# A change to a kernel

A Trainium2 kernel in raw Bass. Each change is traced through the code before it is run; then its result is given, and at the end why.

## The inputs

The reference program's inputs, by name, type and shape:

~~~text
L0_attn_x: float32 [4, 512, 1024]
L0_attn_Wq: float32 [4096, 1024]
L0_attn_Wk: float32 [1024, 1024]
L0_attn_Wv: float32 [1024, 1024]
L0_attn_Wo: float32 [1024, 4096]
L0_attn_q_norm_w: float32 [128]
L0_attn_k_norm_w: float32 [128]
L0_ffn_lora_A: float32 [8, 16, 1024]
L0_ffn_lora_B: float32 [8, 1024, 16]
L0_ffn_W: float32 [1024, 1024]
L0_ffn_bias: float32 [1024]
L0_ffn_lora_weights: float32 [8]
~~~

## The kernel

This version passes the check below. Parts that the changes do not touch are left out, as marked.

~~~python
from contextlib import ExitStack
import concourse.bass as bass
from concourse import mybir
ALU = mybir.AluOpType
ACT = mybir.ActivationFunctionType
F32 = mybir.dt.float32
F32R = mybir.dt.float32r
P = 128
BATCH, S, D = 4, 512, 1024
H, HKV, HD = 32, 8, 128
G = H // HKV
NT = S // P
NK = D // P
TILE = 1024
PW = P * NT * (NT + 1) // 2
# ... lines 16 to 21 left out
HALF = 448
COL = {"q0": 0, "q1": 128, "k": 256, "gate": 384, "q2": 512, "q3": 640, "v": 768}
NP = 7
HW = 2 * NP
P1, P2, P6, P7, P4, P5, P3 = range(NP)
UNIT = [(P1, P2), (P6, P7), (P4,), (P5, P3)]
FRESH = (P1, P6, P4, P5)
CHAINED = {P2: P1, P7: P6, P3: P5}
FILLS = [P1, P2, P7, P4, P6, P5, P3]
# ... lines 31 to 36 stand in the diff
    b, g = divmod(n, HKV)
    if b + 1 == BATCH:
        return []
    at = {(6, 3): range(0, 4), (7, 0): range(4, 10), (7, 1): range(10, 14)}
    return [("x", b + 1, f) for f in at.get((g, j), ())]
# ... lines 42 to 66 left out
TURNS = turn_order()
TR = {key: i for i, key in enumerate(TURNS)}
LO = {key: i for i, key in enumerate(k for k in TURNS if k[0] != "z")}
PROJS = proj_order()
PJ = {key: i for i, key in enumerate(PROJS)}
def u_count(n, p, t):
    return HW * n + 2 * p + t + 1
# ... lines 74 to 77 left out
def build_layer(nc, x_tok, x_first, xT, wa, wo, wT, lora_a, lora_bt, lw, ffn_b, qw, kw, rel, slopes,
                ident, outT):
    with ExitStack() as ctx:
        def sb(name, shape, dt=F32):
            return ctx.enter_context(nc.sbuf_tensor(name, shape, dt))
        def ps(name):
            return ctx.enter_context(nc.psum_tensor(name, [P, 512], F32))
        def sem(name):
            return ctx.enter_context(nc.semaphore(name))
# ... lines 87 to 89 left out
        gate_dram = nc.dram_tensor("gate_dram", [2 * NK, P, S], F32).ap()
        xtok = sb("xtok", [P, NT, D])
        xh, xl = sb("xh", [P, NP, 4, 256], F32R), sb("xl", [P, NP, 4, 256], F32R)
        acc = sb("acc", [P, NK, S])
        wh, wl = sb("wh", [P, 4, 2, HALF], F32R), sb("wl", [P, 4, 2, HALF], F32R)
        wb_hi, wb_lo = sb("wb_hi", [P, 2, TILE], F32R), sb("wb_lo", [P, 2, TILE], F32R)
        raw = sb("raw", [P, NT, 2 * HALF])
# ... lines 97 to 108 stand in the diff
        fb, lw_sb = sb("fb", [P, NK]), sb("lw_sb", [P, 1])
        junk = sb("junk", [P, 2, 3, HD])
        ss, rinv, tmp, lnv = (sb(n, [P, 20]) for n in ("ss", "rinv", "tmp", "lnv"))
        var_x, rinv_x, tmp_x, lnv_x, shift_x = (
            sb(n, [P, NT]) for n in ("var_x", "rinv_x", "tmp_x", "lnv_x", "shift_x"))
        negmax, rowsum, rs_inv = (sb(n, [P, NT]) for n in ("negmax", "rowsum", "rs_inv"))
        bn = sb("bn", [P, NT, 12])
        mv = sb("mv", [P, NT, 2])
        proj_ps = [ps("proj0"), ps("proj1")]
        sc_ps = [ps("sc0"), ps("sc1")]
        tr_ps = [ps("tr0"), ps("tr1"), ps("tr2")]
# ... lines 120 to 131 stand in the diff
        b_in = [sem("b_in0"), sem("b_in1")]
        gate_out = sem("gate_out")
        fin_in = [sem(f"fin_in{i}") for i in range(4)]
        res_out = [sem(f"res_out{i}") for i in range(4)]
        u_done, w_half = sem("u_done"), sem("w_half")
        out_done, s_done, tr_done, pv_done, weff_done = (
# ... lines 138 to 143 stand in the diff
        w_ready, wb_ready, bias_ready, v_ready = (
            sem(n) for n in ("w_ready", "wb_ready", "bias_ready", "v_ready"))
        sum_ready, slope_ready, lora_ready, fin_done = (
            sem(n) for n in ("sum_ready", "slope_ready", "lora_ready", "fin_done"))
        u_dve, scored, rs_ready, prob_ready, tr_free, ot_free, out_free = (
            sem(n) for n in ("u_dve", "scored", "rs_ready", "prob_ready", "tr_free", "ot_free", "out_free"))
        newton, k_ready, q_ready = sem("newton"), sem("k_ready"), sem("q_ready")
        gate_step, gate_ready = sem("gate_step"), sem("gate_ready")
        qkw_step, qkw_ready, lora_scaled, weff_ready = (
            sem(n) for n in ("qkw_step", "qkw_ready", "lora_scaled", "weff_ready"))
        ln_stat, ln_newton, ln_ready, ln_var = (
            sem(n) for n in ("ln_stat", "ln_newton", "ln_ready", "ln_var"))
        fin_step = sem("fin_step")
        prep_t = [sem("prep_t0"), sem("prep_t1")]
        passed = sem("passed")
        CONSTS = 3
        def flat(t, f32=False):
            ap = t[:]
            if len(ap.shape) == 3:
                ap = ap.rearrange("p a n -> p (a n)")
# ... lines 164 to 177 stand in the diff
            if b + 1 == BATCH and c >= 4:
                if c == 7:
                    return e_buf[:], z_buf[:]
                place = flat(raw)[:, (c - 4) * 1024:(c - 4) * 1024 + 1024]
            else:
                place = xtok[:, c % 4, :]
            return place[:, 0:S], place[:, S:2 * S]
# ... lines 185 to 195 left out
        def _(sp):
            def load_w(w):
                if w >= HW * NG:
                    return
                n, at = divmod(w, HW)
                p, h = divmod(at, 2)
                if w >= 4:
                    n_old, at_old = divmod(w - 4, HW)
                    if h == 0:
                        sp.wait_ge(w_half, NP * n_old + at_old // 2 + 1)
                    else:
                        sp.wait_ge(u_done, u_count(n_old, at_old // 2, 1))
                if n < HKV:
                    if p in (P1, P2, P3):
                        sp.wait_ge(prep_bst[h], 32 * (n + 1))
                    else:
                        sp.wait_ge(prep_tst[h], 16 * (n + 1))
                sp.dma_start(w_slot(wl, w, True), wu[(n % HKV * 2 + h) * NP + KEPT.index(p)]
                             ).then_inc(w_in[w % 4], 16)
            def load_product(n, p):
                for h in range(2):
                    load_w(HW * n + 2 * p + h)
# ... lines 218 to 228 left out
            def load_weights(g, h):
                for a in range(2):
                    for tile, src, at, width, c in ((2, 0, 0, 256, 0), (0, 0, 256, 128, 0),
                                                    (0, 128, 320, 128, 1), (4, 0, 64, 256, 1)):
                        rows = wa[g * 6 + tile + a].rearrange("p (k n) -> p k n", k=4)
                        sp.dma_start(prep_tile(g, h, a, c)[:, :, at:at + width],
                                     rows[:, 2 * h:2 * h + 2, src:src + width]
                                     ).then_inc(prep_in[h], 16)
            def load_gate_weights(g, h):
                for a in range(2):
                    rows = weff[g].rearrange("p (k n) -> p k n", k=NK)
                    k = 4 * a + 2 * h
                    sp.dma_start(prep_tile(g, h, a, 0)[:, :, 384:448], rows[:, k:k + 2, 0:64]
                                 ).then_inc(prep_in[h], 16)
# ... lines 243 to 270 stand in the diff
                sp.dma_start(gate_dram[b % 2 * NK + g], z_buf[:]).then_inc(gate_out, 16)
            def load_result(b, half):
                if half == 0 and b + 1 < BATCH:
                    sp.wait_ge(tr_done, TR["x", b + 1, 2 * NP - 1] + 1)
                sp.wait_ge(gate_out, 16 * (HKV * b + 4 * half + 4))
                for c in range(4 * half, 4 * half + 4):
                    x, gate = result_slots(b, c)
                    if b + 1 < BATCH or half == 0:
                        need(sp, res_out[c % 4], 16 * (2 * b + half))
                    sp.dma_start(x, xT[b * NK + c]).then_inc(fin_in[c % 4], 16)
                    sp.dma_start(gate, gate_dram[b % 2 * NK + c]).then_inc(fin_in[c % 4], 16)
            def store_result(b, half):
# ... lines 283 to 336 stand in the diff
                        sp.wait_ge(prep_tst[h], 16 * HKV)
                else:
                    for i in range(4):
                        sp.wait_ge(res_out[i], 16 * 2 * (b - 1))
                sp.dma_start(xtok[:], x_tok[b - 1]).then_inc(x_in, 16)
            def step(n, j):
# ... lines 343 to 347 left out
                if j == 0:
# ... lines 349 to 354 left out
                    if new is not None:
                        sp.wait_ge(prep_tst[1], 16 * new)
# ... lines 357 to 367 left out
                if j == 2:
# ... lines 369 to 373 left out
                    if new is not None:
                        sp.wait_ge(prep_tst[0], 16 * (new + 1))
# ... lines 376 to 389 left out
            for n in range(NG):
                for j in range(G):
                    step(n, j)
            load_b(NV - 1)
            load_result(BATCH - 1, 1)
            store_result(BATCH - 1, 0)
            store_result(BATCH - 1, 1)
# ... lines 397 to 404 stand in the diff
        def _(pe):
            def three(out, hi_l, lo_l, hi_r, lo_r, first, last, onto=False):
                pe.matmul(out, hi_l, hi_r, start=first, stop=False, skip_group_check=onto)
                pe.matmul(out, hi_l, lo_r, start=False, stop=False, skip_group_check=onto)
                return pe.matmul(out, lo_l, hi_r, start=False, stop=last, skip_group_check=onto)
            def proj_bank(key):
                at = PJ[key]
                if at >= 2:
# ... lines 413 to 415 left out
                    elif old[2] == P1:
                        pe.wait_ge(u_act, u_act_count(old[1], P2, old[3]))
# ... lines 418 to 421 left out
            def turn_bank(key):
                at = TR[key]
# ... lines 424 to 430 left out
            def piece(n, p, t):
                if p in FRESH:
                    bank = proj_bank(("u", n, p, t))
                else:
                    bank = proj_ps[PJ["u", n, CHAINED[p], t] % 2]
                    if p == P2:
                        pe.wait_ge(u_act, u_act_count(n, P1, t))
                    else:
                        pe.wait_ge(u_dve, u_dve_count(n, CHAINED[p], t))
                b, g = divmod(n, HKV)
                if g == 0 and t == 0:
                    pe.wait_ge(tr_free, LO["x", b, 2 * FILLS.index(p) + 1] + 1)
                tok = slice(t * P, t * P + P)
                for h in range(2):
                    w = HW * n + 2 * p + h
                    if t == 0:
                        pe.wait_ge(w_ready, w + 1)
                    for i in range(2):
                        k = 2 * h + i
                        mm = three(bank[:, 0:HALF], xh[:, p, k, tok], xl[:, p, k, tok],
                                   wh[:, w % 4, i, :], wl[:, w % 4, i, :],
                                   p in FRESH and k == 0, k == 3, p in CHAINED)
                    if h == 0 and t == 1:
                        mm.then_inc(w_half, 1)
                mm.then_inc(u_done, 1)
            def turn_x(key):
                _, b, f = key
                p = FILLS[f // 2]
                row, col = FILL_AT[p]
                if p in FILL_SUM:
                    pe.wait_ge(sum_ready, 4 * b + FILL_SUM[p])
                else:
                    pe.wait_ge(ln_ready, 4 * b + (4 if p == P4 else 2))
                bank = turn_bank(key)
                for i in range(2):
                    for t in range(2):
                        c = col + (2 * (f % 2) + i) * P
                        mm = pe.transpose(bank[:, i * 256 + t * P:i * 256 + t * P + P],
                                          xtok[:, row + t, c:c + P], ident_sb[:])
                mm.then_inc(tr_done, 1)
            def turn_rows(key, col):
# ... lines 472 to 474 left out
                mm.then_inc(tr_done, 1)
# ... lines 476 to 481 left out
            def turn_gate(n):
                pe.wait_ge(u_dve, u_dve_count(n, P3, 1))
                turn_rows(("z", n), COL["gate"])
            def turn_probs(m, key_tiles):
                for k in key_tiles:
# ... lines 487 to 490 left out
                    mm.then_inc(tr_done, 1)
# ... lines 492 to 522 left out
            def merge_gate(half, k):
                n = half * NK + k
                need(pe, weff_ready, n - 2)
                a, o = slice(k * P, k * P + P), slice(half * 512, half * 512 + 512)
                three(merge_ps[n % 3][:], lora_a_hi[:, a], lora_a_lo[:, a], lora_b_hi[:, o],
                      lora_b_lo[:, o], True, True).then_inc(weff_done, 1)
            pe.wait_ge(ident_in, 16)
            for f in range(4):
                turn_x(("x", 0, f))
# ... lines 532 to 544 stand in the diff
            pe.wait_ge(weff_ready, 2 * NK)
            def step(n, j):
# ... lines 547 to 591 left out
            for k in range(NT):
# ... lines 593 to 595 left out
                for c in range(4):
                    out_proj(v, c)
# ... lines 598 to 607 stand in the diff
                    split_w(HW * n + 2 * p + h)
            def split_b(v):
# ... lines 610 to 612 left out
                act.activation(wb_hi[:, v % 2, :], wb_lo[:, v % 2, :].bitcast(F32), ACT.Copy
                               ).then_inc(wb_hi_done, 1)
            def take_piece(n, p, t):
                act.wait_ge(u_done, u_count(n, p, t))
                act.activation(raw[:, t + 2 if p == P1 else t, 0:HALF],
                               proj_ps[PJ["u", n, P1, t] % 2][:, 0:HALF], ACT.Copy).then_inc(u_act, 1)
            def squares(heads, row, turn):
                need(act, sq_done, turn - 1)
                for i, head in enumerate(heads):
                    at = (("q0", "q1", "k", "q2", "q3").index(head)) * 4 + row
# ... lines 623 to 625 left out
            def square_rows(n, p, t):
                if p == P2:
                    act.wait_ge(u_act, u_act_count(n, P2, t))
# ... lines 629 to 633 left out
            def rsqrt(n, part):
                at, chain = [slice(0, 12), slice(12, 20)][part], 2 * n + part
                act.wait_ge(sq_done, 4 * chain + 4)
                act.activation(lnv[:, at], ss[:, at], ACT.Ln, bias=eps_sb[:, 0:1]).then_inc(ln_done, 1)
                act.wait_ge(ln_done, chain + 1)
                act.activation(rinv[:, at], lnv[:, at], ACT.Exp, scale=-0.5).then_inc(r0_done, 1)
            def take_hi(key, dst, src=None, scale=1.0):
                act.wait_ge(tr_done, TR[key] + 1)
# ... lines 642 to 644 left out
            def x_hi(key):
                p, f = FILLS[key[2] // 2], key[2] % 2
                take_hi(key, xh[:, p, 2 * f:2 * f + 2, :].rearrange("p k n -> p (k n)"))
# ... lines 648 to 666 left out
            def head_out(m):
                act.wait_ge(pv_done, m + 1)
                act.activation(o_hi[:, m % 4 // 2, m % 2, :], ot_ps[:], ACT.Copy).then_inc(ot_hi, 1)
            def values_hi(n):
                act.wait_ge(u_dve, u_dve_count(n, P3, 1))
                act.activation(v_hi[:], raw[:, :, COL["v"]:COL["v"] + HD], ACT.Copy
                               ).then_inc(v_hi_done, 1)
            def gate_in(n):
                key, g = ("z", n), n % HKV
                act.wait_ge(tr_done, TR[key] + 1)
# ... lines 677 to 679 left out
            def gate_exp_of(n):
                act.wait_ge(z_free, n + 1)
                act.activation(e_buf[:], z_buf[:], ACT.Exp, scale=-1.0).then_inc(gate_exp, 1)
            def ln_scale(b, t):
                act.wait_ge(ln_newton, 5 * (b + 1))
                act.activation(xtok[:, t, :], xtok[:, t, :], ACT.Identity, bias=shift_x[:, t:t + 1],
                               scale=rinv_x[:, t:t + 1]).then_inc(ln_ready, 1)
            def ln_rsqrt(b):
                act.wait_ge(ln_var, b + 1)
# ... lines 689 to 717 stand in the diff
            split_product(0, P3)
            keys_hi(0)
            queries_hi(0, 0)
            for p in (P5, P3):
# ... lines 722 to 726 left out
            def step(n, j):
# ... lines 728 to 786 left out
                if j != 2:
                    split_product(*[(n + 1, P7), (n + 1, P5), None, (n + 2, P2)][j])
            for n in range(NG):
                for j in range(G):
                    step(n, j)
            head_out(NH - 1)
# ... lines 793 to 798 stand in the diff
                pool.wait_ge(w_hi_done, w + 1)
                pool.tensor_tensor(w_slot(wl, w), w_slot(wl, w, True), w_slot(wh, w), ALU.subtract
                                   ).then_inc(w_ready, 1)
            def low_product(n, p):
                for h in range(2):
                    low_w(HW * n + 2 * p + h)
            def low_b(v):
# ... lines 806 to 808 left out
                pool.tensor_tensor(wb_lo[:, v % 2, :], wb_lo[:, v % 2, :].bitcast(F32), wb_hi[:, v % 2, :],
                                   ALU.subtract).then_inc(wb_ready, 1)
# ... lines 811 to 821 left out
            def x_sum(b, what):
                r11, r12 = xtok[:, 0:2, 0:512], xtok[:, 0:2, 512:1024]
                r21, r22 = xtok[:, 2:4, 0:512], xtok[:, 2:4, 512:1024]
                if what == P7:
                    pool.wait_ge(ln_ready, 4 * b + 4)
                    pool.tensor_tensor(r21, r11, r21, ALU.subtract).then_inc(sum_ready, 1)
                if what == P6:
                    pool.wait_ge(sum_ready, 4 * b + 1)
                    pool.wait_ge(tr_done, TR["x", b, 5] + 1)
                    pool.tensor_tensor(r21, r22, r21, ALU.subtract).then_inc(sum_ready, 1)
                if what == P5:
                    pool.wait_ge(sum_ready, 4 * b + 2)
                    pool.wait_ge(tr_done, TR["x", b, 1] + 1)
                    pool.tensor_tensor(r11, r21, r11, ALU.add).then_inc(sum_ready, 1)
                if what == P3:
                    pool.wait_ge(tr_done, TR["x", b, 3] + 1)
                    pool.tensor_tensor(r12, r12, r21, ALU.subtract).then_inc(sum_ready, 1)
            def weight_sums(g, h):
                b11, b12, b21, b22 = (prep_tile(g, h, a, c) for a in range(2) for c in range(2))
                c = 4 * g
                pool.wait_ge(prep_bst[h], 32 * (g + 1))
                pool.tensor_tensor(b11, b12, b11, ALU.subtract).then_inc(prep_t[h], 1)
                pool.tensor_tensor(b12, b22, b12, ALU.subtract).then_inc(prep_t[h], 1)
                pool.wait_ge(prep_t[h], c + 1)
                pool.tensor_tensor(b22, b22, b11, ALU.subtract).then_inc(prep_t[h], 1)
                pool.wait_ge(prep_t[h], c + 3)
                pool.tensor_tensor(b21, b21, b22, ALU.subtract).then_inc(prep_t[h], 1)
            pool.wait_ge(lora_hi, 1)
            pool.tensor_tensor(lora_a_lo, lora_a_raw, lora_a_hi, ALU.subtract).then_inc(lora_ready, 1)
            pool.wait_ge(lora_hi, 2)
            pool.tensor_tensor(lora_b_lo, lora_b_raw, lora_b_hi, ALU.subtract).then_inc(lora_ready, 1)
            pool.wait_ge(const_in, 16 * CONSTS)
            for i, (width, factor) in enumerate(((4, 2.0 ** -1), (8, 2.0 ** -2), (16, 2.0 ** -4))):
                need(pool, slope_ready, i)
                pool.tensor_scalar(slope[:, width:2 * width], slope[:, 0:width], factor, None, ALU.mult
                                   ).then_inc(slope_ready, 1)
# ... lines 858 to 870 stand in the diff
                b, g = divmod(n, HKV)
                m, v = 4 * n + j, 4 * n + j - 2
# ... lines 873 to 875 left out
                if (g, j) == (6, 3) and next_x is not None and b > 0:
                    x_sum(next_x, P7)
# ... lines 878 to 894 left out
            def finish(b, half):
                for c in range(4 * half, 4 * half + 4):
                    x, gate = result_slots(b, c)
                    pool.wait_ge(fin_step, b * NK + c + 1)
# ... lines 899 to 906 left out
        def _(dve):
# ... lines 908 to 919 left out
            def ln_stats(b, tiles):
                if b > 0 and 0 in tiles:
                    dve.wait_ge(x_in, 16 * b)
                for t in tiles:
                    if b == 0:
                        dve.wait_ge(x0_in[t], 16)
                    for i in range(2):
                        ins = dve.bn_stats(bn[:, t, 6 * i:6 * i + 6], xtok[:, t, 512 * i:512 * i + 512])
                if 3 not in tiles:
                    return
                ins.then_inc(ln_stat, 1)
                wait_alone(dve, ln_stat, 2 * b + 1)
                for t in range(NT):
                    ins = dve.bn_aggr(mv[:, t, :], bn[:, t, :])
                ins.then_inc(ln_stat, 1)
                dve.wait_ge(ln_stat, 2 * b + 2)
                dve.tensor_scalar(var_x[:], mv[:, :, 1], LN_EPS, None, ALU.add).then_inc(ln_var, 1)
            def ln_factors(b):
                dve.wait_ge(ln_r0, b + 1)
                newton_step(b)
            def row_factors(n, part):
                chain = 2 * n + part
                dve.wait_ge(r0_done, chain + 1)
                at = [slice(0, 12), slice(12, 20)][part]
# ... lines 944 to 952 left out
            def scale_rows(head):
                at = (("q0", "q1", "k", "q2", "q3").index(head)) * 4
# ... lines 955 to 959 left out
            def take_lo(key, dst, hi, src=None, scale=None):
# ... lines 961 to 963 left out
                if scale is None:
                    dve.tensor_tensor(dst, bank, hi, ALU.subtract).then_inc(tr_free, 1)
                else:
                    dve.scalar_tensor_tensor(out=dst, in0=bank, scalar=scale, in1=hi, op0=ALU.mult,
                                             op1=ALU.subtract).then_inc(tr_free, 1)
            def x_lo(key):
                p, f = FILLS[key[2] // 2], key[2] % 2
                take_lo(key, xl[:, p, 2 * f:2 * f + 2, :].rearrange("p k n -> p (k n)"),
                        xh[:, p, 2 * f:2 * f + 2, :].rearrange("p k n -> p (k n)"))
# ... lines 973 to 979 left out
            def take_piece(n, p, t):
                first = p if p in FRESH else CHAINED[p]
                bank = proj_ps[PJ["u", n, first, t] % 2][:, 0:HALF]
                left, right = slice(0, HALF), slice(HALF, 2 * HALF)
                dst, src = {P6: (raw[:, t, right], raw[:, t + 2, left]),
                            P7: (raw[:, t + 2, right], raw[:, t + 2, left]),
                            P4: (raw[:, t + 2, left], raw[:, t + 2, right]),
                            P5: (raw[:, t + 2, right], raw[:, t + 2, right]),
                            P3: (raw[:, t, right], raw[:, t, right])}[p]
                dve.wait_ge(u_done, u_count(n, p, t))
                dve.tensor_tensor(dst, src, bank, ALU.add).then_inc(u_dve, 1)
# ... lines 991 to 999 left out
            def head_out(m):
                o = (slice(None), m % 4 // 2, m % 2, slice(None))
                dve.wait_ge(ot_hi, m + 1)
                dve.tensor_tensor(o_lo[o], ot_ps[:], o_hi[o], ALU.subtract).then_inc(ot_free, 1)
            def add_out(v, c):
                if not 0 <= v:
                    return
# ... lines 1007 to 1012 stand in the diff
                    dve.tensor_tensor(a, a, bank, ALU.add).then_inc(out_free, 1)
            def gate_sum(n):
                dve.wait_ge(gate_exp, n + 1)
                dve.tensor_scalar(e_buf[:], e_buf[:], 1.0, None, ALU.add).then_inc(gate_step, 1)
            def gate_inverse(n, quarter):
                e = e_buf[:, quarter * P:(quarter + 1) * P]
# ... lines 1019 to 1023 left out
            def gate_product(n):
                dve.wait_ge(gate_step, 2 * n + 2)
                dve.tensor_tensor(z_buf[:], z_buf[:], e_buf[:], ALU.mult).then_inc(gate_ready, 1)
            def result(b, c):
# ... lines 1028 to 1030 left out
                dve.tensor_tensor(gate, gate, acc[:, c, :], ALU.mult).then_inc(fin_step, 1)
            def weight_sum(g, h, p):
                b11, b12, b21, b22 = (prep_tile(g, h, a, c) for a in range(2) for c in range(2))
                if p == P5:
                    dve.wait_ge(prep_bst[h], 32 * (g + 1))
                    dve.tensor_tensor(b11, b12, b11, ALU.subtract).then_inc(prep_t[h], 1)
                if p == P7:
                    dve.tensor_tensor(b12, b22, b12, ALU.subtract).then_inc(prep_t[h], 1)
                if p == P6:
                    dve.wait_ge(prep_t[h], 4 * g + 1)
                    dve.tensor_tensor(b22, b22, b11, ALU.subtract).then_inc(prep_t[h], 1)
                if p == P4:
                    dve.wait_ge(prep_t[h], 4 * g + 3)
                    dve.tensor_tensor(b21, b21, b22, ALU.subtract).then_inc(prep_t[h], 1)
# ... lines 1045 to 1080 stand in the diff
            scale_rows("k")
            scale_rows("q0")
            take_piece(0, P5, 0)
# ... lines 1084 to 1090 stand in the diff
            def step(n, j):
                b, g = divmod(n, HKV)
                m, v = 4 * n + j, 4 * n + j - 2
# ... lines 1094 to 1097 left out
                score_max(m, 1)
                if j == 3 and more:
                    scale_rows("q0")
# ... lines 1101 to 1106 stand in the diff
                    queries_lo(n, 1)
                if j == 1:
                    queries_lo(n, 2)
                    queries_lo(n, 3)
                if j == 3 and more:
                    keys_lo(n + 1)
                    queries_lo(n + 1, 0)
                if j == 0:
# ... lines 1115 to 1120 stand in the diff
                for i, u in enumerate(pieces):
                    p, t = u[1:]
                    if p not in (P1, P2):
                        take_piece(*u)
                    if turned:
                        x_lo(turned.pop(0))
# ... lines 1127 to 1175 left out
def kernel(**inputs):
# ... lines 1177 to 1191 left out
    arrays = {
# ... lines 1193 to 1205 left out
        "slopes": np.tile(np.array([start * start ** i for i in range(G)], np.float32), (P, 1)),
# ... lines 1207 to 1215 left out
~~~

## The check

Each version is built for the chip and then run in the instruction-level simulator with its race detector on. The run must end, and the outputs must be finite and agree with the reference within bounds. A version can fail by a data race, a semaphore race, a deadlock, NaN or inf, wrong values, a read of memory that it has not written, or a refusal by the build. The simulator fills memory that was never written with NaN and refuses most reads of bytes that still belong to an earlier tile.

## Change 1, to the kernel above

~~~diff
--- before.py
+++ after.py
@@ -31,6 +31,7 @@
 FILL_AT = {P1: (0, 0), P2: (0, 512), P7: (2, 0), P4: (2, 512), P6: (2, 0), P5: (0, 0), P3: (0, 512)}
 FILL_SUM = {P7: 1, P6: 2, P5: 3, P3: 4}
 KEPT = [P1, P2, P3, P5, P7, P4, P6]
+DIRECT = 2 * P3
 P_AT = [P * i * (i + 1) // 2 for i in range(NT)]
 PT_AT = [sum(S - P * m for m in range(k)) for k in range(NT)]
 def x_fills(n, j):
@@ -97,12 +98,12 @@
         qT_hi, qT_lo = sb("qT_hi", [P, 2, S], F32R), sb("qT_lo", [P, 2, S], F32R)
         kT_hi, kT_lo = sb("kT_hi", [P, S], F32R), sb("kT_lo", [P, S], F32R)
         v_hi, v_lo = sb("v_hi", [P, NT, HD], F32R), sb("v_lo", [P, NT, HD], F32R)
-        prob = sb("prob", [P, PW])
+        misc = sb("misc", [P, PW + 5 * S])
+        prob, bias_sb = misc[:, 0:PW], misc[:, PW:PW + 2 * S].rearrange("p (a n) -> p a n", a=2)
+        z_buf, e_buf, rel_sb = (misc[:, PW + i * S:PW + i * S + S] for i in (2, 3, 4))
         pT_hi, pT_lo = sb("pT_hi", [P, PW], F32R), sb("pT_lo", [P, PW], F32R)
-        bias_sb = sb("bias_sb", [P, 2, S])
         o_hi, o_lo = sb("o_hi", [P, 2, 2, S], F32R), sb("o_lo", [P, 2, 2, S], F32R)
-        z_buf, e_buf = sb("z_buf", [P, S]), sb("e_buf", [P, S])
-        ident_sb, rel_sb = sb("ident_sb", [P, P]), sb("rel_sb", [P, S])
+        ident_sb = sb("ident_sb", [P, P])
         slope = sb("slope", [P, H])
         qw_sb, kw_sb, qkw = sb("qw_sb", [P, 1]), sb("kw_sb", [P, 1]), sb("qkw", [P, 1])
         eps_sb = sb("eps_sb", [P, 1])
@@ -120,12 +121,12 @@
         ot_ps = ps("ot")
         merge_ps = [sc_ps[0], sc_ps[1], ot_ps]
         ident_in, const_in, rel_in = sem("ident_in"), sem("const_in"), sem("rel_in")
-        lw_in, x_in = sem("lw_in"), sem("x_in")
+        lw_in, x_in, fb_in = sem("lw_in"), sem("x_in"), sem("fb_in")
         wo_copied = sem("wo_copied")
         lora_in = [sem("lora_in0"), sem("lora_in1")]
         x0_in = [sem(f"x0_in{t}") for t in range(NT)]
         wt_in = [sem(f"wt_in{k}") for k in range(NK)]
-        weff_out = sem("weff_out")
+        weff_out = [sem("weff_out0"), sem("weff_out1")]
         prep_in, prep_bst = [sem("prep_in0"), sem("prep_in1")], [sem("prep_bst0"), sem("prep_bst1")]
         prep_tst = [sem("prep_tst0"), sem("prep_tst1")]
         w_in = [sem(f"w_in{i}") for i in range(4)]
@@ -138,6 +139,7 @@
             sem(n) for n in ("out_done", "s_done", "tr_done", "pv_done", "weff_done"))
         u_act, w_hi_done, wb_hi_done = sem("u_act"), sem("w_hi_done"), sem("wb_hi_done")
         exp_done, tr_hi, ot_hi, v_hi_done = (sem(n) for n in ("exp_done", "tr_hi", "ot_hi", "v_hi_done"))
+        gate_cols = sem("gate_cols")
         sq_done, ln_done, r0_done = sem("sq_done"), sem("ln_done"), sem("r0_done")
         z_free, gate_exp, lora_hi = sem("z_free"), sem("gate_exp"), sem("lora_hi")
         ln_log, ln_r0 = sem("ln_log"), sem("ln_r0")
@@ -164,14 +166,18 @@
             elif len(ap.shape) == 4:
                 ap = ap.rearrange("p a b n -> p (a b n)")
             return ap.bitcast(F32) if f32 else ap
+        def prep_place(g, h):
+            if (g, h) == (0, 1):
+                return misc[:]
+            return flat(acc if (g, h) in ((0, 0), (1, 0)) else xtok)
         def prep_tile(g, h, a, c):
-            place, at = flat(xtok if g > 0 else raw if h else acc), 2 * a + c
-            return place[:, at * 896:at * 896 + 896].rearrange("p (k n) -> p k n", k=2)
-        def wt_slot(k):
-            if k < 4:
-                return [prob, bias_sb[:].rearrange("p a n -> p (a n)")][k // 2][:, k % 2 * 512:k % 2 * 512 + 512]
-            return [z_buf[:], e_buf[:], rel_sb[:], flat(acc)[:, 3584:4096]][k - 4]
-        lora_a_raw, lora_b_raw = flat(raw)[:, 0:TILE], flat(raw)[:, TILE:2 * TILE]
+            at = 2 * a + c
+            return prep_place(g, h)[:, at * 896:at * 896 + 896].rearrange("p (k n) -> p k n", k=2)
+        def wt_slot(half, k):
+            if half == 1:
+                return flat(xtok)[:, 512 * k:512 * k + 512]
+            return flat(raw)[:, 512 * k:512 * k + 512] if k < 7 else flat(acc)[:, 3584:4096]
+        lora_a_raw, lora_b_raw = misc[:, 0:TILE], misc[:, TILE:2 * TILE]
         lora_a_hi, lora_a_lo = flat(qT_hi), flat(qT_lo)
         lora_b_hi, lora_b_lo = wb_hi[:, 1, :], wb_lo[:, 1, :]
         def result_slots(b, c):
@@ -243,28 +249,30 @@
                     sp.dma_start(prep_tile(g, h, a, 1)[:, :, 0:64], rows[:, k:k + 2, 64:128]
                                  ).then_inc(prep_in[h], 16)
             def store_halves(g, h):
-                sp.wait_ge(prep_in[h], 192 * (g + 1))
-                place = flat(xtok if g > 0 else raw if h else acc)
+                sp.wait_ge(prep_in[h], 192 * (g + 1) - 64)
+                if g == 0:
+                    sp.wait_ge(gate_cols, NK)
+                place = prep_place(g, h)
                 kept = wu[(g * 2 + h) * NP:(g * 2 + h) * NP + 3].rearrange("s p n -> p s n")
                 sp.dma_start(kept[:, 0, :], place[:, 0:896]).then_inc(prep_bst[h], 16)
                 sp.dma_start(kept[:, 1:3, :], place[:, 2 * 896:4 * 896].rearrange("p (s n) -> p s n", s=2)
                              ).then_inc(prep_bst[h], 16)
             def store_sums(g, h):
                 sp.wait_ge(prep_t[h], 4 * (g + 1))
-                place = flat(xtok if g > 0 else raw if h else acc)
+                place = prep_place(g, h)
                 kept = wu[(g * 2 + h) * NP + 3:(g * 2 + h) * NP + 7].rearrange("s p n -> p s n")
                 sp.dma_start(kept, place[:, 0:4 * 896].rearrange("p (s n) -> p s n", s=4)
                              ).then_inc(prep_tst[h], 16)
             def load_gate_rows(half):
                 for k in range(NK):
-                    sp.dma_start(wt_slot(k), wT[k][:, half * 512:half * 512 + 512]
+                    sp.dma_start(wt_slot(half, k), wT[k][:, half * 512:half * 512 + 512]
                                  ).then_inc(wt_in[k], 16)
-            def store_gate_rows(half, chunks):
-                for k in chunks:
+            def store_gate_rows(half):
+                for k in range(NK):
                     sp.wait_ge(weff_ready, half * NK + k + 1)
                     sp.dma_start(weff.rearrange("c d (k o) -> d c k o", k=NK)[:, 4 * half:4 * half + 4, k, :],
-                                 wt_slot(k).rearrange("p (c o) -> p c o", o=P)
-                                 ).then_inc(weff_out, 16)
+                                 wt_slot(half, k).rearrange("p (c o) -> p c o", o=P)
+                                 ).then_inc(weff_out[half], 16)
             def store_gate(n):
                 b, g = divmod(n, HKV)
                 sp.wait_ge(gate_ready, n + 1)
@@ -283,54 +291,37 @@
                 for c in range(4 * half, 4 * half + 4):
                     sp.wait_ge(fin_done, b * NK + c + 1)
                     sp.dma_start(outT[b * NK + c], result_slots(b, c)[0]).then_inc(res_out[c % 4], 16)
-            sp.dma_start(lora_a_raw, lora_a).then_inc(lora_in[0], 16)
-            sp.dma_start(lora_b_raw, lora_bt).then_inc(lora_in[1], 16)
-            for n in range(8):
-                sp.dma_start(lw_sb[16 * n:16 * n + 16, :],
-                             lw[n:n + 1, :].to_broadcast([16, 1])).then_inc(lw_in, 16)
-            sp.dma_start(xtok[:, 0, :], x_first[:, 0, :]).then_inc(x0_in[0], 16)
-            sp.dma_start(ident_sb[:], ident).then_inc(ident_in, 16)
-            for t in range(1, NT):
+            for t in range(NT):
                 sp.dma_start(xtok[:, t, :], x_first[:, t, :]).then_inc(x0_in[t], 16)
             load_gate_rows(0)
-            for dst, src in ((slope[:, 0:G], slopes), (qw_sb[:], qw), (kw_sb[:], kw)):
-                sp.dma_start(dst, src).then_inc(const_in, 16)
-            sp.dma_start(fb[:], ffn_b).then_inc(lw_in, 16)
             load_weights(0, 0)
             sp.wait_ge(lora_ready, 2)
             load_weights(0, 1)
-            store_gate_rows(0, range(NK))
-            sp.wait_ge(weff_out, 16 * NK)
-            for h in range(2):
-                load_gate_weights(0, h)
+            store_gate_rows(0)
             store_halves(0, 0)
             store_halves(0, 1)
-            load_product(0, P1)
-            load_product(0, P2)
+            sp.wait_ge(tr_done, TR["x", 0, 2 * NP - 1] + 1)
             load_gate_rows(1)
+            store_sums(0, 0)
             store_sums(0, 1)
-            store_sums(0, 0)
-            load_product(0, P6)
-            sp.wait_ge(tr_done, TR["x", 0, 2 * NP - 1] + 1)
+            sp.wait_ge(weff_out[0], 16 * NK)
+            sp.wait_ge(prep_tst[0], 16)
             load_weights(1, 0)
             load_gate_weights(1, 0)
-            load_product(0, P7)
-            store_gate_rows(1, range(4))
-            load_product(0, P4)
+            sp.wait_ge(prep_tst[1], 16)
+            sp.dma_start(rel_sb[:], rel).then_inc(rel_in, 16)
+            store_gate_rows(1)
+            load_product(0, P3)
             store_halves(1, 0)
-            store_gate_rows(1, range(4, NK))
             copy_b(0)
-            load_product(0, P5)
-            sp.wait_ge(weff_out, 32 * NK)
-            sp.dma_start(rel_sb[:], rel).then_inc(rel_in, 16)
-            load_product(0, P3)
-            store_sums(1, 0)
-            sp.wait_ge(prep_tst[0], 16 * 2)
+            sp.wait_ge(weff_out[1], 16 * NK)
             load_weights(1, 1)
             load_gate_weights(1, 1)
+            load_w(HW)
             store_halves(1, 1)
-            load_product(1, P1)
+            load_w(HW + 1)
             load_product(1, P2)
+            store_sums(1, 0)
             def load_x(b):
                 if b == 1:
                     for h in range(2):
@@ -397,8 +388,8 @@
             for i in range(4):
                 sp.wait_ge(res_out[i], 16 * 2 * BATCH)
             sp.wait_ge(gate_out, 16 * NG)
-            sp.wait_ge(weff_out, 32 * NK)
             for h in range(2):
+                sp.wait_ge(weff_out[h], 16 * NK)
                 sp.wait_ge(prep_bst[h], 32 * HKV)
                 sp.wait_ge(prep_tst[h], 16 * HKV)
         @block.tensor
@@ -532,13 +523,21 @@
             pe.wait_ge(lora_ready, 2)
             for k in range(NK):
                 merge_gate(0, k)
-            for f in range(4, 2 * NP):
+            for f in range(4, 7):
                 turn_x(("x", 0, f))
-            for p in range(NP):
+            for i, (p, t) in enumerate(((P1, 0), (P1, 1), (P2, 0), (P2, 1))):
+                piece(0, p, t)
+                if i < 3:
+                    turn_x(("x", 0, 7 + i))
+            for f in range(10, 2 * NP):
+                turn_x(("x", 0, f))
+            for i, (p, t) in enumerate(((P6, 0), (P6, 1), (P7, 0), (P7, 1))):
+                piece(0, p, t)
+                merge_gate(1, 2 * i)
+                merge_gate(1, 2 * i + 1)
+            for p in (P4, P5, P3):
                 for t in range(2):
                     piece(0, p, t)
-                    if 2 * p + t < NK:
-                        merge_gate(1, 2 * p + t)
                 if p == P5:
                     turn_keys(0)
                     turn_queries(0, 0)
@@ -598,10 +597,31 @@
         @block.scalar
         def _(act):
             act.preload_act_table_set("natural_log_exp_and_others")
+            def split_first(p):
+                a, c = {P1: (0, 0), P2: (1, 0), P6: (1, 1), P7: (0, 1), P4: (1, 0), P5: (0, 0)}[p]
+                for h in range(2):
+                    w = 2 * p + h
+                    if p in (P1, P2):
+                        act.wait_ge(prep_in[h], 128)
+                        act.wait_ge(gate_cols, NK)
+                    else:
+                        act.wait_ge(prep_t[h], 4 if p in (P4, P5) else 3)
+                        if h == 0:
+                            act.wait_ge(w_half, p - 1)
+                        else:
+                            act.wait_ge(u_done, u_count(0, p - 2, 1))
+                    act.activation(wh[:, w % 4], prep_tile(0, h, a, c), ACT.Copy).then_inc(w_hi_done, 1)
+            def gate_columns(k):
+                a, h, i = k // 4, k % 4 // 2, k % 2
+                act.wait_ge(weff_ready, k + 1)
+                at = 2 * a * 896 + i * HALF + 384
+                dst = prep_place(0, h)[:, at:at + 1024].rearrange("p (c n) -> p c n", c=2)[:, :, 0:64]
+                act.activation(dst, wt_slot(0, k)[:, 0:P].rearrange("p (c n) -> p c n", c=2), ACT.Copy
+                               ).then_inc(gate_cols, 1)
             def split_w(w):
                 if w >= HW * NG:
                     return
-                act.wait_ge(w_in[w % 4], 16 * (w // 4 + 1))
+                act.wait_ge(w_in[w % 4], 16 * ((w - DIRECT) // 4 + 1))
                 act.activation(w_slot(wh, w), w_slot(wl, w, True), ACT.Copy).then_inc(w_hi_done, 1)
             def split_product(n, p):
                 for h in range(2):
@@ -689,29 +709,47 @@
                 act.activation(lnv_x[:], var_x[:], ACT.Ln).then_inc(ln_log, 1)
                 act.wait_ge(ln_log, b + 1)
                 act.activation(rinv_x[:], lnv_x[:], ACT.Exp, scale=-0.5).then_inc(ln_r0, 1)
+            act.dma_start(lora_a_raw, lora_a).then_inc(lora_in[0], 16)
+            act.dma_start(lora_b_raw, lora_bt).then_inc(lora_in[1], 16)
+            act.dma_start(ident_sb[:], ident).then_inc(ident_in, 16)
+            for n in range(8):
+                act.dma_start(lw_sb[16 * n:16 * n + 16, :],
+                              lw[n:n + 1, :].to_broadcast([16, 1])).then_inc(lw_in, 16)
+            for dst, src in ((slope[:, 0:G], slopes), (qw_sb[:], qw), (kw_sb[:], kw)):
+                act.dma_start(dst, src).then_inc(const_in, 16)
+            act.dma_start(fb[:], ffn_b).then_inc(fb_in, 16)
             act.wait_ge(lora_in[0], 16)
             act.activation(lora_a_hi, lora_a_raw, ACT.Copy).then_inc(lora_hi, 1)
+            ln_rsqrt(0)
+            ln_scale(0, 0)
+            ln_scale(0, 1)
             act.wait_ge(lora_scaled, 1)
             act.activation(lora_b_hi, lora_b_raw, ACT.Copy).then_inc(lora_hi, 1)
-            ln_rsqrt(0)
-            for t in range(NT):
-                ln_scale(0, t)
-            for f in range(2 * NP):
+            ln_scale(0, 2)
+            ln_scale(0, 3)
+            for f in range(4):
                 x_hi(("x", 0, f))
-            act.wait_ge(qkw_ready, 1)
-            act.wait_ge(lw_in, 16 * 9)
-            split_product(0, P1)
-            split_product(0, P2)
-            act.wait_ge(prep_tst[1], 16)
-            for p in (P1, P2):
-                for t in range(2):
-                    take_piece(0, p, t)
-            split_product(0, P6)
+            for k in range(NK):
+                gate_columns(k)
+            split_first(P1)
+            for f in range(4, 7):
+                x_hi(("x", 0, f))
+            split_first(P2)
+            act.wait_ge(weff_out[0], 16 * NK)
+            for i, (p, t) in enumerate(((P1, 0), (P1, 1), (P2, 0), (P2, 1))):
+                take_piece(0, p, t)
+                if i < 3:
+                    x_hi(("x", 0, 7 + i))
+            for f in range(10, 2 * NP):
+                x_hi(("x", 0, f))
+            split_first(P6)
             for t in range(2):
                 square_rows(0, P2, t)
-            split_product(0, P7)
-            split_product(0, P4)
-            split_product(0, P5)
+            split_first(P7)
+            act.wait_ge(qkw_ready, 1)
+            act.wait_ge(fb_in, 16)
+            split_first(P4)
+            split_first(P5)
             for t in range(2):
                 square_rows(0, P4, t)
             rsqrt(0, 0)
@@ -793,6 +831,13 @@
             split_b(NV - 1)
         @block.gpsimd
         def _(pool):
+            def low_first(p):
+                a, c = {P7: (0, 1), P4: (1, 0), P5: (0, 0)}[p]
+                for h in range(2):
+                    w = 2 * p + h
+                    pool.wait_ge(w_hi_done, w + 1)
+                    pool.tensor_tensor(wl[:, w % 4], prep_tile(0, h, a, c), wh[:, w % 4], ALU.subtract
+                                       ).then_inc(w_ready, 1)
             def low_w(w):
                 if w >= HW * NG:
                     return
@@ -858,13 +903,12 @@
             wait_alone(pool, slope_ready, 3)
             for p in (P7, P6, P5, P3):
                 x_sum(0, p)
-            low_product(0, P1)
-            low_product(0, P2)
-            for p in (P6, P7, P4, P5, P3):
-                low_product(0, p)
+            low_first(P7)
+            low_first(P4)
+            low_first(P5)
+            low_product(0, P3)
             pool.wait_ge(rel_in, 16)
             bias_of(0)
-            weight_sums(1, 1)
             low_product(1, P1)
             low_product(1, P2)
             def step(n, j):
@@ -1007,6 +1051,8 @@
                 bank = proj_ps[PJ["o", v, c] % 2][:]
                 a = acc[:, v % 2 * 4 + c, :]
                 dve.wait_ge(out_done, 4 * v + c + 1)
+                if (v, c) == (0, 0):
+                    dve.wait_ge(prep_tst[0], 32)
                 if v % 32 < 2:
                     dve.tensor_copy(a, bank).then_inc(out_free, 1)
                 else:
@@ -1045,36 +1091,55 @@
             def weight_sums(g, h):
                 for p in (P5, P7, P6, P4):
                     weight_sum(g, h, p)
+            def low_first(p):
+                a, c = {P1: (0, 0), P2: (1, 0), P6: (1, 1)}[p]
+                for h in range(2):
+                    w = 2 * p + h
+                    dve.wait_ge(w_hi_done, w + 1)
+                    dve.tensor_tensor(wl[:, w % 4], prep_tile(0, h, a, c), wh[:, w % 4], ALU.subtract
+                                      ).then_inc(w_ready, 1)
             def merge_gate(half, k):
                 n = half * NK + k
                 dve.wait_ge(wt_in[k], 16 * (half + 1))
                 dve.wait_ge(weff_done, n + 1)
-                w = wt_slot(k)
+                w = wt_slot(half, k)
                 dve.tensor_tensor(w, w, merge_ps[n % 3][:], ALU.add).then_inc(weff_ready, 1)
             dve.memset(eps_sb[:], HD * RMS_EPS)
+            ln_stats(0, range(NT))
             dve.wait_ge(lora_in[1], 16)
-            dve.wait_ge(lw_in, 16 * 9)
+            dve.wait_ge(lw_in, 16 * 8)
             dve.tensor_scalar(lora_b_raw, lora_b_raw, lw_sb[:, 0:1], LORA_SCALE, ALU.mult, ALU.mult
                               ).then_inc(lora_scaled, 1)
-            ln_stats(0, range(NT))
+            ln_factors(0)
             dve.wait_ge(const_in, 16 * CONSTS)
             dve.tensor_tensor(qkw[:], qw_sb[:], kw_sb[:], ALU.mult).then_inc(qkw_step, 1)
             dve.wait_ge(qkw_step, 1)
             dve.tensor_scalar(qkw[:], qkw[:], float(HD) ** 0.5, None, ALU.mult).then_inc(qkw_ready, 1)
-            ln_factors(0)
             for f in range(4):
                 x_lo(("x", 0, f))
             for k in range(NK):
                 merge_gate(0, k)
-            for f in range(4, 2 * NP):
+            low_first(P1)
+            for f in range(4, 7):
                 x_lo(("x", 0, f))
-            weight_sums(0, 1)
-            weight_sums(0, 0)
-            for k in range(4):
-                merge_gate(1, k)
+            low_first(P2)
+            x_lo(("x", 0, 7))
+            for p in (P5, P7, P6):
+                weight_sum(0, 0, p)
+            x_lo(("x", 0, 8))
+            weight_sum(0, 1, P5)
+            x_lo(("x", 0, 9))
+            weight_sum(0, 1, P7)
+            weight_sum(0, 1, P6)
+            for f in range(10, 2 * NP):
+                x_lo(("x", 0, f))
+            low_first(P6)
+            weight_sum(0, 0, P4)
+            weight_sum(0, 1, P4)
             for i, (p, t) in enumerate(((P6, 0), (P6, 1), (P7, 0), (P7, 1))):
                 take_piece(0, p, t)
-                merge_gate(1, 4 + i)
+                merge_gate(1, 2 * i)
+                merge_gate(1, 2 * i + 1)
             take_piece(0, P4, 0)
             take_piece(0, P4, 1)
             row_factors(0, 0)
@@ -1084,7 +1149,6 @@
             take_piece(0, P5, 1)
             keys_lo(0)
             queries_lo(0, 0)
-            weight_sums(1, 0)
             take_piece(0, P3, 0)
             take_piece(0, P3, 1)
             scale_rows("q1")
@@ -1101,6 +1165,8 @@
                 score_max(m, 2)
                 score_max(m, 3)
                 row_sums_inverse(m)
+                if n == 0 and j == 0:
+                    weight_sums(1, 0)
                 if m > 0:
                     head_out(m - 1)
                 if j == 0:
@@ -1115,6 +1181,8 @@
                     row_factors(n, 1)
                     scale_rows("q2")
                     scale_rows("q3")
+                    if n == 0:
+                        weight_sums(1, 1)
                 late_gate = g == 7 and next_x
                 pieces, fills = unit_pieces(n, j), x_fills(n, j)
                 turned = []
~~~

### Trace

1. The hunks in order.
 - Constants: `DIRECT = 2 * P3` = 12.
 - Buffers: `misc` [128, 3840] absorbs `prob`, `bias_sb`, `z_buf`, `e_buf` and `rel_sb`.
 - Semaphores: `fb_in`, `weff_out[0..1]` and `gate_cols` are new.
 - Places: `prep_place` puts (0,0) and (1,0) in `acc`, (0,1) in `misc` and the rest in `xtok`. `wt_slot` uses `raw` plus the tail of `acc` for half 0, and `xtok` for half 1. The LoRA rows go to `misc`.
 - SP: stores and loads are reordered, and the first six products of n = 0 are no longer loaded.
 - PE: fills, pieces and merges are interleaved.
 - ACT: start DMAs, `split_first` and `gate_columns`; the `w_in` count is shifted.
 - Pool: `low_first` for P7, P4, P5; `weight_sums(1, 1)` is removed.
 - DVE: `low_first` for P1, P2, P6; weight sums are spread out; `add_out` gets a wait.

2. Sizes. PW = 128·4·5/2 = 1280, so `misc` has 1280 + 2560 = 3840 columns. The four tiles of (0,1) need 4·896 = 3584, which fit. `raw` has 4·896 = 3584 = 7·512 columns, so `wt_slot(0, 0..6)` fills it, and slot 7 sits at `acc` 3584:4096, just past the tiles of (0,0).

3. Does `gate_columns` address the right columns? For a = 1, i = 1, at = 1792 + 448 + 384 = 2624. The second block starts at 3136 = 3·896 + 448, which is column 0 of row i in tile c = 1. The slice ends at 3648, inside both places. `load_weights` fills c0 0:384 and c1 64:448, so the gate columns are disjoint from its DMAs. The copy waits `weff_ready` k + 1, which follows PE's `lora_ready` 2, so the LoRA bytes in `misc` are already used up.

4. Counts on `prep_in`. `load_weights` gives 8·16 = 128 and the gate load gives 64. The new threshold `192 * (g + 1) - 64` is 128 for g = 0 and 320 for g = 1. Both totals are exact.

5. Counts on `w_in`. w = 12 uses semaphore 0 with threshold 16·((12−12)//4+1) = 16, and w = 14 uses semaphore 2 with 16. These are the first loads on those semaphores, so the shift by DIRECT is right.

6. Slot reuse in `split_first`. For P6 (p = 2, w = 4, 5), h = 0 waits `w_half` 1, the first half of P1 on its second token tile, and h = 1 waits `u_done` u_count(0,0,1) = 2. For P5 (p = 5), h = 0 waits `w_half` 4, which is P7. Slots are therefore not overwritten early.

7. `w_ready` now has two incrementing engines. DVE runs `low_first` for P1, P2, P6 (w = 0..5) and Pool for P7, P4, P5 (w = 6..11). PE waits `pe.wait_ge(w_ready, w + 1)`, which assumes that increments arrive in the order of w. Is Pool's w = 6 ordered behind DVE's w = 4 and 5?
 - Pool waits `w_hi_done` 7. ACT gives the seventh increment in `split_first(P7)`, h = 0.
 - That call waits `prep_t[0]` 3, `w_half` 2 (P2) and nothing from `low_first(P6)`. The three sums P5, P7, P6 of half 0 come before `x_lo` 8, well ahead of DVE's `low_first(P6)`.
 - ACT's own earlier work is `split_first(P6)` and `square_rows(0, P2, t)`. The printed wait there is on `u_act`; part of that body is left out.
 - Pool's preceding `x_sum` calls wait `ln_ready`, `sum_ready` and `tr_done`, none later than fill 5.
 
 So after `w_hi_done` reaches 7, Pool may increment while DVE is still in `x_lo` 11..13 or at w = 4.

8. The consequence on PE. After P2, PE does fills 10 to 13 and then `piece(0, P6, 0)`, waiting `w_ready` 5. The value is 4 after P1 and P2. Either DVE's w = 4 or Pool's w = 6 can make it 5. If Pool's comes first, PE reads `wl[:, 0]` before its low part for P6 is written. PE's own position cannot hold Pool back, because `split_first(P7)` h = 0 needs only P2's pieces. Likewise, the wait for 6 can be met by a mixture. The old code had Pool alone on this semaphore, in order of w. The Trainium skill's architecture overview says engines run their own streams and synchronize only through semaphores, so nothing else orders the two.

9. Do the later ones repair it? `split_first(P4)` waits `prep_t` 4, and DVE's `weight_sum(0, h, P4)` follows `low_first(P6)`, so w = 8 onward is ordered. Only w = 6 and 7 against 4 and 5 are exposed.

10. Reuse of `acc`. SP does `store_sums(0, 0)`, waits `weff_out[0]` 128 and `prep_tst[0]` 16, then `load_weights(1, 0)` writes `acc` tiles 0 to 3. Who still reads them? ACT's `split_first` and Pool's `low_first` for P7, P4, P5 use `prep_tile(0, 0, ...)`, the same bytes 0:2688. P5's split of w = 10 needs `w_half` 4, i.e. P7 half through on PE. SP has no wait on `w_ready` or `w_hi_done` there; `prep_t[0]` 4 only says the sums exist. The load can thus overwrite tiles P4 and P5 unread: a second fault, a data race.

11. `rel_sb` at 3328:3840 overlaps only tile (1,1) of `misc`, P6's. `prep_tst[1]` 16 follows `prep_t[1]` 4, which DVE issues after its P6 lows; ACT's read is earlier through `w_hi_done`. The two are in order.

12. `raw` reuse: ACT waits `weff_out[0]` 128 before `take_piece`. Half 1 rows enter `xtok` after fill 13 is turned, and all `x_sum` writes precede that turn. With `weff_out` split in two, half 1 does not count toward that wait. The LoRA operands are F32R tiles as before, and the new DMAs issue from ACT, which is allowed.

13. A stall? `store_halves` needs `gate_cols` 8, which ACT gives before `split_first(P1)`; `weight_sum` P5 needs `prep_bst` 32, issued before SP waits for fill 13. No cycle appears.

14. Ranking. Two faults stand: the unordered `w_ready` increments of DVE and Pool against PE's wait for 5, and the reload of `acc` over tiles still to be read. Pool's w = 6 and PE's wait both come before the sums are stored and the reload is issued, so the semaphore race should be met first; the data race is the close alternative.

Verdict before the run: it fails with a semaphore race (chance of passing: 4 in 100).

### Result

The version failed with a semaphore race.

~~~text
SemaphoreRace: Pool (I-26330) increments semaphore 167:w_ready from 6 to 7 and is not ordered after PE (I-2134)'s wait for it >= 5, which can be met by DVE (I-28203) (incremented it to 5) and also by this update: on hardware the wait may pass after either.
~~~

## Trying a fix

Steps 7 and 8 found this fault. The message's increment "from 6 to 7" of `w_ready` is Pool's w = 6 from `low_first(P7)`; PE's wait ">= 5" is for P6's first half, w = 4, met here by DVE. Pool must start behind DVE's sixth increment. Step 10's `acc` reload also gets a wait.

~~~diff
--- before.py
+++ after.py
@@ -307,4 +307,5 @@
             sp.wait_ge(weff_out[0], 16 * NK)
             sp.wait_ge(prep_tst[0], 16)
+            sp.wait_ge(w_ready, 2 * P5 + 1)
             load_weights(1, 0)
             load_gate_weights(1, 0)
@@ -904,4 +905,5 @@
             for p in (P7, P6, P5, P3):
                 x_sum(0, p)
+            pool.wait_ge(w_ready, 2 * P7)
             low_first(P7)
             low_first(P4)
~~~

2 * P7 = 6 puts all Pool increments behind the DVE increments that PE counts. 2 * P5 + 1 = 11 covers the reads of `acc` by ACT and Pool for w = 10. DVE reaches w = 5 without Pool's low parts, and PE passes P7 without the g = 1 load, so no cycle shows. What remains is a fault in left-out lines, such as the step code that now shares `misc` or receives the moved sums. Chance of passing: 77 in 100.

The patched version passed the check.

The run confirms that both waits build, end and give values within bounds in the simulator; the version was not run on a chip. The patch cures the semaphore race: all Pool increments of `w_ready` now follow DVE's. It gives up any overlap of Pool's w = 6 with DVE's last fills, up to `x_lo` 13, and its P6 lows. "Pool must start behind" holds only while one semaphore is kept; a separate one for DVE would do too. The `acc` wait was not tested alone.

## Why change 1 failed

The rule is the message's: an increment that a wait did not count, but that could also meet it, must be ordered after that wait or after the increments it counted. That engines meet only through semaphores is the Trainium skill's architecture overview. Before the change Pool alone incremented `w_ready`, in order of w, so a count named an item. The result on a chip could be wrong (not run): PE could read slot 0 of `wl` still holding P1's low part.

The trace in hindsight. The forecast was right. Steps 7 and 8 decided it.

Step 14 is false where it says "both come before the sums are stored". `store_sums(0, 0)` needs `prep_t[0]` 4, which follows DVE's P6 lows, not Pool's w = 6 nor PE's wait; the code orders neither before the store.

Step 10 calls 0:2688 bytes, but these are columns of `acc`, of four bytes each. Its second fault, the reload of `acc`, is not in the message. The patched version closes it with `sp.wait_ge(w_ready, 2 * P5 + 1)`, that is 11, Pool's low of w = 10; no run showed that fault. Step 7 notes that part of the body of `square_rows` is left out and concludes all the same; the message settles that doubt. Step 8's "needs only P2's pieces" is too narrow: ACT's queue puts `x_hi` 10 to 13 before `split_first(P7)`, and these need PE's fills. Those fills come before PE's wait for 5, so the conclusion stands.

To carry over. When part of the work behind a counting semaphore moves to a second engine, check for each threshold whether the other engine's later increment can meet it; a count identifies an item only if every increment that the wait is not meant to count, but that could also meet it, is ordered after the wait or after the increments that it is meant to count.
